# A change to a kernel

A Trainium2 kernel in Tile. Each change is traced through the code before it is run; then its result is given, and at the end why.

## The inputs

From the reference program:

~~~python
kernel_name = 'mk_adaln_d2_jaxref_r8_9d8ab7'
~~~

The reference program's inputs, by name, type and shape:

~~~text
L0_attn_x: float32 [8, 512, 128]
L0_attn_ln1_w: float32 [128]
L0_attn_ln1_b: float32 [128]
L0_attn_ln2_w: float32 [128]
L0_attn_ln2_b: float32 [128]
L0_attn_q_w: float32 [128, 128]
L0_attn_q_b: float32 [128]
L0_attn_k_w: float32 [128, 128]
L0_attn_k_b: float32 [128]
L0_attn_v_w: float32 [128, 128]
L0_attn_v_b: float32 [128]
L0_attn_o_w: float32 [128, 128]
L0_attn_o_b: float32 [128]
L0_attn_in_proj_w: float32 [128, 512]
L0_attn_conv_w: float32 [256, 4]
L0_attn_conv_b: float32 [256]
L0_attn_x_proj_w: float32 [256, 40]
L0_attn_dt_w: float32 [8, 256]
L0_attn_dt_b: float32 [256]
L0_attn_A_log: float32 [256, 16]
L0_attn_D_param: float32 [256]
L0_attn_ssm_out_w: float32 [256, 128]
L0_attn_mix_weight: float32 [128]
L0_attn_ffn_w1: float32 [128, 512]
L0_attn_ffn_b1: float32 [512]
L0_attn_ffn_w2: float32 [512, 128]
L0_attn_ffn_b2: float32 [128]
L0_ffn_Wr1: float32 [128, 32]
L0_ffn_br1: float32 [32]
L0_ffn_Wr2: float32 [32, 8]
L0_ffn_br2: float32 [8]
L0_ffn_Ws1: float32 [128, 512]
L0_ffn_bs1: float32 [512]
L0_ffn_Ws2: float32 [512, 128]
L0_ffn_bs2: float32 [128]
L0_ffn_We1: float32 [8, 128, 512]
L0_ffn_be1: float32 [8, 512]
L0_ffn_We2: float32 [8, 512, 128]
L0_ffn_be2: float32 [8, 128]
L0_c: float32 [8, 128]
L0_wmod: float32 [128, 768]
L1_attn_Wq: float32 [128, 128]
L1_attn_bq: float32 [128]
L1_attn_Wk: float32 [128, 128]
L1_attn_bk: float32 [128]
L1_attn_Wv: float32 [128, 128]
L1_attn_bv: float32 [128]
L1_ffn_W_r: float32 [128, 128]
L1_ffn_W_k: float32 [128, 128]
L1_ffn_W_v: float32 [128, 128]
L1_ffn_mu_r: float32 [128]
L1_ffn_mu_k: float32 [128]
L1_c: float32 [8, 128]
L1_wmod: float32 [128, 768]
~~~

## The kernel

This version passes the check below. Parts that the changes do not touch are left out, as marked.

~~~python
from contextlib import ExitStack
from itertools import chain
import concourse.bass as bass
import concourse.tile as tile
from concourse import mybir
from concourse._compat import with_exitstack
F32 = mybir.dt.float32
BF16 = mybir.dt.bfloat16
U32 = mybir.dt.uint32
AF = mybir.ActivationFunctionType
ALU = mybir.AluOpType
AX = mybir.AxisListType
PSUM = bass.MemoryType.PSUM
DRAM = bass.MemoryType.DRAM
P = 128
NB = 8
T = 512
NTT = T // P
C = 128
NH, HD = 16, 8
NG = NH // 4
HV = HD + 1
DI, DS, DC, DR = 256, 16, 4, 8
NDI = DI // P
NE = 8
FF = 512
NFF = FF // P
H1, D1 = 8, 16
PADS = 65 - NB
NEG = -1.0e30
EPS = 1e-5
MIX, REST, SECOND = range(3)
_VEC = [
# ... lines 34 to 38 left out
_WA = [
# ... lines 40 to 42 left out
_WB = [("qkv", 3 * C), ("r", C), ("k", C), ("v", C)]
_ROW = [("v_b", NH * HV), ("br2", NE), ("qkv_b", 3 * C)]
_CONST = [
    ("ident", P), ("centre", P), ("mean", 1), ("den", 4), ("iota", NE),
]
_MASK = [("mask", P), ("maskT", P)]
def _cols(spec):
    at, out = 0, {}
    for name, n in spec:
        out[name] = (at, at + n)
        at += n
    return out, at
VEC, NVEC = _cols(_VEC)
WA, NWA = _cols(_WA)
WB, NWB = _cols(_WB)
ROW, NROW = _cols(_ROW)
CST, NCST = _cols(_CONST)
MSK, NMSK = _cols(_MASK)
class Step(float):
    def __new__(cls, cost, lag=0.0, pe=None):
        self = super().__new__(cls, cost)
        self.lag, self.pe = lag, cost if pe is None else pe
        return self
SOON = 0.06
# ... lines 67 to 84 left out
):
    nc = tc.nc
    const = ctx.enter_context(tc.tile_pool(name="const", bufs=1))
    pmm = ctx.enter_context(tc.tile_pool(name="pmm", bufs=3, space=PSUM))
    dram = ctx.enter_context(tc.tile_pool(name="dram", bufs=2, space=DRAM))
    io = ctx.enter_context(tc.tile_pool(name="io", bufs=1))
    lnp = ctx.enter_context(tc.tile_pool(name="lnp", bufs=1))
    cst_sb = const.tile([P, NCST], F32, name="cst_sb")
    nc.sync.dma_start(out=cst_sb, in_=cst)
    vec_sb = const.tile([P, NVEC], F32, name="vec_sb")
    nc.scalar.dma_start(out=vec_sb, in_=vec)
    wa_sb = const.tile([P, NWA], F32, name="wa_sb")
    nc.scalar.dma_start(out=wa_sb, in_=wa)
    dtw_sb = const.tile([DR, DI], F32, name="dtw_sb")
    nc.gpsimd.dma_start(out=dtw_sb, in_=dtw)
    wr2_sb = const.tile([32, NE], F32, name="wr2_sb")
    nc.gpsimd.dma_start(out=wr2_sb, in_=wr2)
    row_sb = const.tile([P, NROW], F32, name="row_sb")
    nc.gpsimd.dma_start(out=row_sb, in_=row.partition_broadcast(P))
    def cv(name, j=0, n=1):
        a, _ = VEC[name]
        return vec_sb[:, a + j : a + j + n]
    def cw(name):
        a, b = WA[name]
        return wa_sb[:, a:b]
    def cc(name):
        a, b = CST[name]
        return cst_sb[:, a:b]
    def crow(name):
        a, b = ROW[name]
        return row_sb[:, a:b]
# ... lines 116 to 120 left out
    ident_b = const.tile([P, P], BF16, name="ident_b")
    nc.vector.tensor_copy(ident_b, ident)
    masks_b = const.tile([P, NMSK], BF16, name="masks_b")
    mask_b, maskT_b = (masks_b[:, a:b] for a, b in (MSK["mask"], MSK["maskT"]))
    own = const.tile([P, 10 + NG + NDI * DS + NB], F32, name="own")
# ... lines 126 to 128 left out
    omu = own[:, 4:6]
    mhalf = own[:, 6:10]
    nc.gpsimd.memset(mhalf, -0.5)
    xT = const.tile([P, NB, T], F32, name="xT")
    def mm_tile(name):
        return pmm.tile([P, 512], F32, tag="mm", name=name)
    mods = []
    with tc.tile_pool(name="modp", bufs=1) as modp:
        msk_sb = modp.tile([P, NMSK], F32, name="msk_sb")
        nc.gpsimd.dma_start(out=msk_sb, in_=msk)
        nc.vector.tensor_copy(masks_b, msk_sb)
        for l in range(2):
            wm = modp.tile([P, 6, C], F32, name=f"wm{l}")
            nc.sync.dma_start(out=wm, in_=wmod[l].rearrange("p (j c) -> p j c", j=6))
            ct = modp.tile([P, NB], F32, name=f"ct{l}")
            nc.sync.dma_start(out=ct, in_=cT[l])
            st = modp.tile([P, NB], F32, name=f"st{l}")
# ... lines 146 to 151 left out
            md = const.tile([P, 6, NB], F32, name=f"mod{l}")
# ... lines 153 to 155 left out
            for j in (2, 5):
                sg = modp.tile([P, NB], F32, name=f"sg{l}_{j}")
                nc.vector.tensor_scalar(sg, md[:, j, :], 0.0, 2.0, ALU.is_ge, ALU.mult)
                ab = modp.tile([P, NB], F32, name=f"ab{l}_{j}")
# ... lines 160 to 165 left out
    def mod(l, j, b):
        return mods[l][:, j, b : b + 1]
# ... lines 168 to 176 left out
    nc.vector.tensor_scalar(omu[:, 0:1], cv("mu_r"), -1.0, 1.0, ALU.mult, ALU.add)
    nc.vector.tensor_scalar(omu[:, 1:2], cv("mu_k"), -1.0, 1.0, ALU.mult, ALU.add)
    def weave(*parts):
        live = []
        for k, (pieces, whole, begin, end) in enumerate(parts):
            live.append([begin, k, iter(pieces), (end - begin) / whole, 0.0])
        now = 0.0
        while live:
            part = min(live, key=lambda p: (p[0] + SOON * max(0.0, p[4] - now), p[1]))
            cost = next(part[2], None)
            if cost is None:
                live.remove(part)
                continue
            part[0] += cost * part[3]
            now += getattr(cost, "pe", cost)
            part[4] = now + getattr(cost, "lag", 0.0)
    marks = []
    def mark(ins):
        marks[:] = [ins.ins]
    def paced(pieces):
        pieces, cost = iter(pieces), 0.0
        while cost is not None:
            if marks:
                with tc.issue_after(marks[0]):
                    cost = next(pieces, None)
            else:
                cost = next(pieces, None)
            if cost is not None:
                yield cost
    def alone(*parts):
        for _ in chain(*parts):
            pass
    def normalised(src, name, lane, cost=0.9, n=T, ring=mm_tile, wait=0.0):
# ... lines 210 to 213 left out
        sq = lnp.tile([P, T], F32, tag=f"ln_s{lane}", name=f"{name}_s")
        nc.scalar.activation(sq[:, :n], mps, AF.Square)
        d = lnp.tile([P, T], F32, tag=f"ln_d{lane}", name=f"{name}_d")[:, :n]
# ... lines 217 to 220 left out
        for j, (_, lo) in enumerate(blocks):
# ... lines 222 to 228 left out
        sd = lnp.tile([P, NTT], F32, tag=f"ln_r{lane}", name=f"{name}_r")
        nj = len(blocks)
        nc.vector.tensor_scalar(sd[:, :nj], vps[:, :nj], EPS, None, ALU.add)
        nc.gpsimd.tensor_tensor(sd[:, :nj], sd[:, :nj], mhalf[:, :nj], ALU.pow)
        yield Step(cost + wait, 5.0, 0.9)
        rps = ring(f"{name}_rb")
        for j, (k, lo) in enumerate(blocks):
# ... lines 236 to 244 left out
        return d
    def layernorm(dst, src, scale, bias, name, lane, cost=0.9, n=T, ring=mm_tile, wait=0.0):
        d = yield from normalised(src, name, lane, cost, n, ring, wait)
        nc.scalar.activation(dst, d, AF.Identity, bias=bias, scale=scale)
        yield Step(cost, 1.3, 0.0)
    U = T // NB
    NQ = NB // 2
    wb_sb = const.tile([P, NWB], F32, name="wb_sb")
    at2 = []
    def cwb(name):
        lo, hi = WB[name]
        return wb_sb[:, lo:hi]
    def half(k):
        return slice(U * k, U * k + U)
    def attention2(s, at):
        hT = at.tile([P, 2, T], F32, tag="pr", name=f"hT{s}", bufs=2)[:, 0, :]
        yield from layernorm(hT, xT[:, s, :], mod(1, 1, s), mod(1, 0, s), f"lnc{s}", SECOND)
        kv = at.tile([P, NB, 2, C], F32, tag="kv", name=f"kv{s}", bufs=1)
        q = at.tile([P, NQ, C], F32, tag="q2", name=f"q2_{s}", bufs=1)
        bias = crow("qkv_b").unsqueeze(1)
        for i0 in range(0, NB, 2):
            ps = mm_tile(f"kv{s}_{i0}")
            for i in range(2):
                for k in range(2):
                    nc.tensor.matmul(
                        ps[half(k), 2 * C * i : 2 * C * (i + 1)],
                        lhsT=hT[:, (i0 + i) * U : (i0 + i + 1) * U],
                        rhs=cwb("qkv")[:, C:],
                        start=True,
                        stop=True,
                    )
            nc.vector.tensor_add(
                kv[:, i0 : i0 + 2, :, :].rearrange("p i k c -> p i (k c)"),
                ps.rearrange("p (i c) -> p i c", i=2),
                bias[:, :, C:].to_broadcast([P, 2, 2 * C]),
            )
            yield Step(0.9, 0.8)
        ps = mm_tile(f"q2{s}")
        for i in range(NQ):
            for k in range(2):
                nc.tensor.matmul(
                    ps[half(k), C * i : C * (i + 1)],
                    lhsT=hT[:, (NQ * k + i) * U : (NQ * k + i + 1) * U],
                    rhs=cwb("qkv")[:, :C],
                    start=True,
                    stop=True,
                )
        nc.vector.tensor_add(
            q, ps.rearrange("p (i c) -> p i c", i=NQ), bias[:, :, :C].to_broadcast([P, NQ, C])
        )
        yield Step(0.9, 3.0)
        yield from paced(attended(s, at, q, kv))
    def attended(s, at, q, kv):
        sc = at.tile([P, NQ, NB, H1], F32, tag="sc", name=f"sc{s}", bufs=1)
        def summed(last):
            i, pr = last
            nc.vector.tensor_reduce(
                sc[:, i, :, :].rearrange("p j h -> p (j h)"),
                pr.rearrange("p j (h d) -> p (j h) d", d=D1),
                AX.X,
                ALU.add,
            )
        last = None
        for i in range(NQ):
            pr = at.tile([P, NB, C], F32, tag="pr", name=f"pr{s}_{i}", bufs=2)
# ... lines 310 to 317 left out
        scale = float(D1) ** -0.5
        s3 = [P, NQ, NB, H1]
        mx = at.tile([P, NQ, H1], F32, tag="mx", name=f"mx{s}", bufs=1)
# ... lines 321 to 324 left out
        nc.scalar.activation(sc, sc, AF.Exp, scale=scale)
        nc.scalar.activation(mx, mx, AF.Exp, scale=-scale)
        sm = at.tile([P, NQ, H1], F32, tag="sm", name=f"sm{s}", bufs=1)
# ... lines 328 to 333 left out
        ao = at.tile([P, NQ, C], F32, tag="ao", name=f"ao1_{s}", bufs=1)
        def gathered(last):
            i, pr = last
            nc.vector.tensor_reduce(ao[:, i, :], pr.rearrange("p j c -> p c j"), AX.X, ALU.add)
        last = None
        for i in range(NQ):
            pr = at.tile([P, NB, C], F32, tag="pr", name=f"pv{s}_{i}", bufs=2)
# ... lines 341 to 354 left out
        kept = dram.tile([NB, U, C], F32, tag=f"ao{s}", name=f"kept{s}", bufs=1)
# ... lines 356 to 360 left out
    def load_x(b):
        xin = io.tile([P, NTT, C], F32, tag="xio", name=f"xin{b}")
        nc.sync.dma_start(out=xin, in_=x[b].rearrange("(j p) c -> p j c", p=P))
        ps = mm_tile(f"xT{b}")
        for j in range(NTT):
            nc.tensor.transpose(ps[:, j * P : (j + 1) * P], xin[:, j, :], ident)
        nc.scalar.copy(xT[:, b, :], ps)
    with ExitStack() as l0:
        banks = l0.enter_context(ExitStack())
        psc = banks.enter_context(tc.tile_pool(name="psc", bufs=2, space=PSUM))
        pacc = banks.enter_context(tc.tile_pool(name="pacc", bufs=1, space=PSUM))
        act = l0.enter_context(tc.tile_pool(name="act", bufs=1))
        ssm = l0.enter_context(tc.tile_pool(name="ssm", bufs=2))
        wk = l0.enter_context(tc.tile_pool(name="wk", bufs=2))
        a2 = l0.enter_context(tc.tile_pool(name="a2", bufs=2))
        mpad = const.tile([P, NTT, 4, 32], F32, name="mpad")
        nc.gpsimd.memset(mpad, 0.0)
        def quadrant(i):
            return slice(32 * i, 32 * i + 32)
        def attention(b):
            h, xn = ready[b]
            va = act.tile([P, NTT, NH * HV + 32 - HV], F32, tag="va", name=f"va{b}", bufs=2)
# ... lines 383 to 400 left out
            def projections(g):
# ... lines 402 to 405 left out
                qT = act.tile([P, T], F32, tag="qT", name=f"qT{b}_{g}", bufs=2)
# ... lines 407 to 412 left out
                kT = act.tile([P, T], F32, tag="kT", name=f"kT{b}_{g}", bufs=2)
# ... lines 414 to 416 left out
            def products(name, mask, parts):
                tiles = [
                    psc.tile([P, 2, 512], F32, tag="sc", name=f"{name}_{pr}") for pr in range(2)
# ... lines 420 to 438 left out
            STEPS = ((0, 1), (2,), (3,))
            def maxima(g, step, lag=0.0):
                qT, kT = qTs[g], kTs[g]
                parts, c0 = [], 0
                for qi in STEPS[step]:
                    n = (qi + 1) * P
                    parts.append((c0, n, c0 + qi * P, qT[:, qi * P : n], kT[:, :n]))
                    c0 += n
                tiles = products(f"s{b}_{g}_{step}", mask_b, parts)
                for qi, (a, n, _, _, _) in zip(STEPS[step], parts):
                    for pr in range(2):
                        mark(
                            nc.vector.tensor_reduce(
                                mpad[:, qi, 2 * pr : 2 * pr + 2, HD : HD + 1],
                                tiles[pr][:, :, a : a + n],
                                AX.X,
                                ALU.max,
                                negate=True,
                            )
                        )
                yield Step(0.6 + 0.25 * c0 / P, 2.2 + lag)
            def shifts(g):
                ps = mm_tile(f"mT{b}_{g}")
                for qi in range(NTT):
                    nc.tensor.transpose(
                        ps[:, qi * P : (qi + 1) * P],
                        mpad[:, qi, :, :].rearrange("p i d -> p (i d)"),
                        ident,
                    )
                mark(nc.vector.tensor_add(qTs[g], qTs[g], ps))
                avs[g] = pacc.tile([P, T], F32, tag="acc", name=f"av{b}_{g}")
                yield Step(1.2, 3.0, 0.5)
            exs = {}
            def exponentials(g, step, lag):
# ... lines 473 to 481 left out
                for pr in range(2):
                    t = wk.tile([P, 2, T], F32, tag="ex", name=f"ex{b}_{g}_{step}_{pr}")
# ... lines 484 to 487 left out
            def values(g, step):
# ... lines 489 to 502 left out
                if step == len(STEPS) - 1:
                    a = act.tile([P, T], F32, tag="at", name=f"at{b}_{g}", bufs=3)
                    nc.scalar.copy(a, avs.pop(g))
                    sums[g] = a
            def projected(g):
                a = sums.pop(g)
                dps = mm_tile(f"den{b}_{g}")
                for j in range(NTT):
                    nc.tensor.matmul(
                        dps[:, 4 * j : 4 * j + 4],
                        lhsT=a[:, j * P : (j + 1) * P],
                        rhs=den_w,
                        start=True,
                        stop=True,
                    )
                rd = wk.tile([P, NTT * 4], F32, tag="rd", name=f"rd{b}_{g}")
                nc.vector.reciprocal(rd, dps[:, : NTT * 4])
                yield Step(0.9, 2.2)
                rps = mm_tile(f"rb{b}_{g}")
                for j in range(NTT):
                    for i in range(4):
                        nc.tensor.matmul(
                            rps[quadrant(i), j * P : (j + 1) * P],
                            lhsT=rd[:, 4 * j + i : 4 * j + i + 1].to_broadcast([P, 32]),
                            rhs=ident,
                            start=True,
                            stop=True,
                        )
                mark(nc.vector.tensor_mul(a, a, rps))
                yield Step(0.9, 2.2)
                sums[g] = a
                if g % 2 == 0:
                    return
                ps = mm_tile(f"ao{b}_{g}")
                for k in (g - 1, g):
                    nc.tensor.matmul(
                        ps,
                        lhsT=cw("o")[:, k * C : (k + 1) * C],
                        rhs=sums.pop(k),
                        start=(k == g - 1),
                        stop=(k == g),
                    )
                if g == 1:
                    ao = wk.tile([P, T], F32, tag="th", name=f"ao_sb{b}")
                    nc.scalar.activation(ao, ps, AF.Identity, bias=ob_a, scale=alpha)
                    nc.gpsimd.tensor_add(h, h, ao)
                else:
                    nc.vector.scalar_tensor_tensor(h, ps, alpha, h, op0=ALU.mult, op1=ALU.add)
                yield 1.8
            def one(pieces, lag=0.0):
                for cost in pieces:
                    yield Step(cost, max(lag, getattr(cost, "lag", 0.0)))
                    break
# ... lines 556 to 558 left out
            for g in range(NG):
# ... lines 560 to 574 left out
                if g + 1 < NG:
                    yield from maxima(g + 1, len(STEPS) - 1, 0.8)
                yield from others
            yield from projected(NG - 1)
        def ssm_inputs(b, xn):
            xc, zs = [], []
            for c in range(NDI):
                ps = mm_tile(f"xs{b}_{c}")
# ... lines 583 to 585 left out
                t = act.tile([P, T], F32, tag=f"xc{c}", name=f"xc{b}_{c}")
# ... lines 587 to 600 left out
            for c in range(NDI):
# ... lines 602 to 609 left out
                t = act.tile([P, T], F32, tag=f"zs{c}", name=f"zs{b}_{c}")
# ... lines 611 to 624 left out
            xd = wk.tile([80, T], F32, tag="xd", name=f"xd_sb{b}", bufs=1)
            nc.scalar.copy(xd, ps[:80, :])
            yield Step(1.7, 1.5)
            bc = dram.tile([2, DS, T], F32, tag="bc", name=f"bc{b}")
# ... lines 629 to 631 left out
            for c in range(NDI):
# ... lines 633 to 640 left out
                e = wk.tile([P, T], F32, tag="th", name=f"dte{b}_{c}")
                nc.scalar.activation(e, ps, AF.Abs, bias=cv("dt_b", c))
                nc.scalar.activation(e, e, AF.Exp, scale=-1.0)
                u = act.tile([P, T], F32, tag=f"dt{c}", name=f"dtu{b}_{c}")
                nc.scalar.activation(u, ps, AF.Relu, bias=cv("dt_b", c))
                w = act.tile([P, T], F32, tag=f"dtx{c}", name=f"dtw{b}_{c}")
# ... lines 647 to 659 left out
        def ssm_scan(b, h, xc, zs, bc, dt, dtx):
            NN = 2
            units = [(n0, c) for n0 in range(0, DS, NN) for c in range(NDI)]
            das, bcs, summed = {}, {}, []
            def decays(n0, c):
                da = ssm.tile([P, NN, T], F32, tag="da", name=f"da{b}_{n0}_{c}", bufs=4)
                for n in range(NN):
                    nc.scalar.activation(
                        da[:, n, :], dt[c], AF.Exp, scale=A_sb[:, c, n0 + n : n0 + n + 1]
                    )
                das[n0, c] = da
            def add(n0, c, hs):
                y = xc[c]
                if n0 == 0:
                    nc.vector.scalar_tensor_tensor(
                        y, y, cv("D", c), hs[:, 0, :], op0=ALU.mult, op1=ALU.add
                    )
                    nc.gpsimd.tensor_add(y, y, hs[:, 1, :])
                else:
                    nc.vector.tensor_add(hs[:, 0, :], hs[:, 0, :], hs[:, 1, :])
                    nc.gpsimd.tensor_add(y, y, hs[:, 0, :])
            decays(*units[0])
            for u, (n0, c) in enumerate(units):
                if c == 0:
                    bcs = [
                        ssm.tile([P, NN, T], F32, tag=f"bc{k}", name=f"bc{b}_{n0}_{k}")
# ... lines 686 to 694 left out
                hs = ssm.tile([P, NN, T], F32, tag="hs", name=f"hs{b}_{n0}_{c}", bufs=3)
# ... lines 696 to 717 left out
            for c in range(NDI):
# ... lines 719 to 724 left out
                )
            nc.vector.scalar_tensor_tensor(h, ps, beta, h, op0=ALU.mult, op1=ALU.add)
            yield 1.0
        def head(b):
            load_x(b)
            yield Step(0.5, 1.5)
            h = act.tile([P, T], F32, tag="h", name=f"h{b}", bufs=3)
            yield from layernorm(h, xT[:, b, :], mod(0, 1, b), mod(0, 0, b), f"lna{b}", MIX)
            xn = act.tile([P, T], F32, tag="xn", name=f"xn{b}", bufs=2)
            yield from layernorm(xn, h, cv("ln1_w"), cv("ln1_b"), f"ln1{b}", MIX)
            ready[b] = (h, xn)
        def tail(b, h):
            h2 = wk.tile([P, T], F32, tag="tr", name=f"h2{b}", bufs=1)
            yield from layernorm(h2, h, cv("ln2_w"), cv("ln2_b"), f"ln2{b}", REST, 1.4, wait=1.6)
            hid = []
            for m in range(NFF):
                ps = mm_tile(f"f1{b}_{m}")
                nc.tensor.matmul(
                    ps, lhsT=cw("f1")[:, m * P : (m + 1) * P], rhs=h2, start=True, stop=True
                )
                t = wk.tile([P, T], F32, tag="hid", name=f"hid{b}_{m}", bufs=4)
                nc.scalar.activation(t, ps, AF.Gelu, bias=cv("ffn_b1", m))
                hid.append(t)
            yield Step(3.4, 2.5)
            ps = mm_tile(f"f2{b}")
            for m in range(NFF):
                nc.tensor.matmul(
                    ps,
                    lhsT=cw("f2")[:, m * C : (m + 1) * C],
                    rhs=hid[m],
                    start=(m == 0),
                    stop=(m == NFF - 1),
                )
            nc.vector.scalar_tensor_tensor(h, ps, cv("ffn_b2"), h, op0=ALU.add, op1=ALU.add)
            nc.vector.scalar_tensor_tensor(
                xT[:, b, :], h, mod(0, 2, b), xT[:, b, :], op0=ALU.mult, op1=ALU.add
            )
            yield Step(3.4, 2.5)
            hm = act.tile([P, T], F32, tag="hm", name=f"hm{b}")
            yield from layernorm(
                hm, xT[:, b, :], mod(0, 4, b), mod(0, 3, b), f"lnb{b}", REST, 1.4, wait=1.6
            )
            yield from routing(b, hm)
        def routing(b, hm):
            ps = mm_tile(f"r1{b}")
            nc.tensor.matmul(ps[:32, :], lhsT=cw("r1"), rhs=hm, start=True, stop=True)
            r1 = wk.tile([32, T], F32, tag="tr", name=f"r1_sb{b}", bufs=1)
# ... lines 772 to 783 left out
            def wide(t):
                return t.unsqueeze(2).to_broadcast(sh)
            def over(t):
                return t.unsqueeze(1).to_broadcast(sh)
            lg = wk.tile(sh, F32, tag="lg", name=f"lg_sb{b}", bufs=1)
# ... lines 789 to 791 left out
            st = wk.tile([P, 6, NTT], F32, tag="rst", name=f"rst{b}")
# ... lines 793 to 800 left out
            top = wk.tile(sh, F32, tag="top", name=f"top{b}", bufs=1)
            ti = wk.tile(sh, U32, tag="ti", name=f"ti{b}", bufs=1)
# ... lines 803 to 805 left out
            tf = wk.tile(sh, F32, tag="tf", name=f"tf{b}", bufs=1)
# ... lines 807 to 814 left out
            we = wk.tile(sh, F32, tag="we", name=f"we{b}")
# ... lines 816 to 821 left out
        def dispatch(b, we):
            ps = mm_tile(f"wT{b}")
            for j in range(NTT):
                nc.tensor.transpose(ps[:NE, j * P : (j + 1) * P], we[:, j, :], ident)
            wT = wk.tile([NE, T], F32, tag="tr", name=f"wT_sb{b}", bufs=1)
            nc.scalar.copy(wT, ps[:NE, :])
            wd = dram.tile([NE, T], F32, tag="wd", name=f"wd{b}")
            nc.sync.dma_start(out=wd, in_=wT)
            return wd
        def experts(b, hm, we):
            acc = wk.tile([P, T], F32, tag="moe", name=f"moe{b}", bufs=1)
            wd = None
            for e in range(NE + 1):
                we1 = wk.tile([P, FF], F32, tag="we1", name=f"we1{b}_{e}")
                nc.sync.dma_start(out=we1, in_=w1[:, e, :])
                we2 = wk.tile([P, NFF, C], F32, tag="we2", name=f"we2{b}_{e}")
                nc.sync.dma_start(out=we2, in_=w2[:, e, :, :])
                hid = []
                for m in range(NFF):
                    ps = mm_tile(f"e1{b}_{e}_{m}")
                    nc.tensor.matmul(
                        ps, lhsT=we1[:, m * P : (m + 1) * P], rhs=hm, start=True, stop=True
                    )
                    t = wk.tile([P, T], F32, tag="hid", name=f"eh{b}_{e}_{m}", bufs=4)
                    nc.scalar.activation(t, ps, AF.Silu, bias=cv("b1", e * NFF + m))
                    hid.append(t)
                yield Step(3.4, 2.6)
                if e == 1:
                    wd = dispatch(b, we)
                    yield 0.5
                if e:
                    wb = wk.tile([P, T], F32, tag="wb", name=f"wb{b}_{e}")
                    nc.sync.dma_start(out=wb, in_=wd[e - 1 : e, :].partition_broadcast(P))
                ps = mm_tile(f"e2{b}_{e}")
                for m in range(NFF):
                    nc.tensor.matmul(
                        ps,
                        lhsT=we2[:, m, :],
                        rhs=hid[m],
                        start=(m == 0),
                        stop=(m == NFF - 1),
                    )
                if e:
                    nc.vector.scalar_tensor_tensor(
                        wb, ps, cv("b2", e), wb, op0=ALU.add, op1=ALU.mult
                    )
                    nc.gpsimd.tensor_add(acc, acc, wb)
                else:
                    nc.vector.tensor_scalar(acc, ps, cv("b2", 0), None, ALU.add)
                yield Step(3.4, 0.8)
            nc.vector.scalar_tensor_tensor(
                xT[:, b, :], acc, mod(0, 5, b), xT[:, b, :], op0=ALU.mult, op1=ALU.add
            )
        ready, inputs, routed = {}, {}, {}
        nc.sync.dma_start(out=wb_sb, in_=wb)
        def finish(b, h):
            yield from tail(b, h)
            yield from experts(b, *routed.pop(b))
        def some(pieces, n):
            for _ in range(n):
                cost = next(pieces, None)
                if cost is None:
                    break
                yield cost
        def after(b):
            yield from ssm_inputs(b, ready[b][1])
        BEGUN = 7
        ahead = attention(0)
        alone(head(0), after(0), some(ahead, BEGUN))
        with tc.manual_schedule(engines={mybir.EngineType.PE, mybir.EngineType.Activation, mybir.EngineType.DVE}):
            behind = None
            for b in range(NB):
                h = ready[b][0]
                parts = [(ahead, 64.3, 0.0, 1.0)]
                parts.append((paced(ssm_scan(b, h, *inputs.pop(b))), 19.3, 0.0, 0.83))
                if b + 1 < NB:
                    parts.append((head(b + 1), 9.5, 0.1, 0.55))
                if b >= 2:
                    parts.append((attention2(b - 2, a2), 23.4, 0.0, 1.0))
                if b + 1 < NB:
                    parts.append((after(b + 1), 9.8, 0.8, 0.97))
                    ahead = attention(b + 1)
                    parts.append((some(ahead, BEGUN), 7.3, 0.85, 1.0))
                if behind:
                    parts.append((behind, 92.0, 0.0, 1.0))
                weave(*parts)
                behind = finish(b, h)
            banks.close()
            pl1 = l0.enter_context(tc.tile_pool(name="pl1", bufs=5, space=PSUM))
            def l1_tile(name):
                return pl1.tile([P, 512], F32, tag="mm", name=name)
            LAST = NB - 1
            def halves_of(pool, tag, name, bufs):
                t = pool.tile([P, 2, T], F32, tag=tag, name=name, bufs=bufs)
                return t[:, 0, :], t[:, 1, :]
            def kept2(name):
                t = wk.tile([P, 2, T], F32, tag="ex", name=name)
                return t.rearrange("p k t -> p (k t)").rearrange("p (i k u) -> p i k u", k=2, u=U)
            now, past = kept2("now"), kept2("past")
            x7, x0 = (
                act.tile([P, T], F32, tag=f"xc{k}", name=f"xz{k}").rearrange(
                    "p (i u) -> p i u", u=U
                )
                for k in range(2)
            )
            nc.vector.memset(past[:, :, 1, 0:1], 0.0)
            gate = own[:, 10 + NG + NDI * DS :]
            nc.vector.tensor_scalar(gate, mods[1][:, 5, :], 0.5, None, ALU.mult)
            def eights(i):
                return xT[:, i, :].rearrange("p (u s) -> p s u", s=NB)
            def rows(t):
                return t.rearrange("(u s) c -> u s c", s=NB)
            def mixed_channels(name, n, cur, prev, t, r):
                for k, mu in enumerate(("mu_r", "mu_k")):
                    tk = t[k] if len(cur.shape) == 2 else t[k].rearrange(
                        "p (a b) -> p a b", a=cur.shape[1]
                    )
                    nc.scalar.activation(tk, prev, AF.Identity, scale=omu[:, k : k + 1])
                    nc.vector.scalar_tensor_tensor(
                        tk, cur, cv(mu), tk, op0=ALU.mult, op1=ALU.add
                    )
                yield 0.9
                ps = l1_tile(f"ck{name}")[:, :n]
                nc.tensor.matmul(ps, lhsT=cwb("k"), rhs=t[1], start=True, stop=True)
                nc.vector.tensor_scalar(t[1], ps, 0.0, None, ALU.max)
                nc.scalar.activation(t[1], t[1], AF.Square)
                ps = l1_tile(f"cr{name}")[:, :n]
                nc.tensor.matmul(ps, lhsT=cwb("r"), rhs=t[0], start=True, stop=True)
                nc.scalar.activation(r, ps, AF.Tanh, scale=0.5)
                yield 1.8
                ps = l1_tile(f"cv{name}")[:, :n]
                nc.tensor.matmul(ps, lhsT=cwb("v"), rhs=t[1], start=True, stop=True)
                nc.vector.scalar_tensor_tensor(r, r, 1.0, ps, op0=ALU.add, op1=ALU.mult)
                yield 0.9
            def stored(name, r, n, o, outs):
                ps = l1_tile(f"oT{name}")
                for j in range(n):
                    nc.tensor.transpose(
                        ps[:, j * P : (j + 1) * P], r[:, j * P : (j + 1) * P], ident
                    )
                nc.scalar.copy(o[:, :n, :], ps[:, : n * P].rearrange("p (j c) -> p j c", c=C))
                for k in range(2):
                    nc.sync.dma_start(out=outs[k], in_=o[half(k), :n, :])
            def late(tag, name):
                return act.tile([P, T], F32, tag=tag, name=name)
            def fetched(i0):
                two = halves_of(ssm, "bc0", f"ai{i0}", 2)
                for i, ai in zip((i0, i0 + 1), two):
                    ai = ai.rearrange("p (j c) -> p j c", c=C)
                    for s in range(LAST):
                        nc.sync.dma_start(out=ai[half(s % 2), s // 2, :], in_=at2[s][i])
                    fetch[i] = ai
            fetch = {}
            def mixing(i, lane):
                N = LAST * U
                M = N - U
                ai = fetch.pop(i)
                xa, hp = (t[:, :N] for t in halves_of(ssm, "da", f"xa{i}", 4))
                ps = l1_tile(f"aoT{i}")
                for j in range(LAST // 2):
                    nc.tensor.transpose(ps[:, j * P : (j + 1) * P], ai[:, j, :], ident)
                nc.tensor.transpose(ps[:, N - U : N], ai[:U, LAST // 2, :], ident[:U, :U])
                nc.vector.scalar_tensor_tensor(
                    xa.rearrange("p (s u) -> p s u", u=U),
                    ps[:, :N].rearrange("p (s u) -> p s u", u=U),
                    mod(1, 2, i),
                    eights(i)[:, :LAST, :],
                    op0=ALU.mult,
                    op1=ALU.add,
                )
                yield 0.9
                yield from layernorm(
                    hp, xa, mod(1, 4, i), mod(1, 3, i), f"lnd{i}", lane, 0.9, N, l1_tile
                )
                nc.scalar.copy(x0[:, i, :], xa[:, :U])
                nc.scalar.copy(now[:, i, 1, :], hp[:, :U])
                nc.scalar.copy(past[:, i, 0, :], hp[:, N - U :])
                t = [v[:, :M] for v in halves_of(ssm, "hs", f"mix{i}", 3)]
                r = late(f"zs{i % 2}", f"rg{i}")[:, :M]
                yield from mixed_channels(i, M, hp[:, U:], hp[:, :M], t, r)
                nc.vector.scalar_tensor_tensor(
                    r, r, gate[:, i : i + 1], xa[:, U:], op0=ALU.mult, op1=ALU.add
                )
                yield 0.9
                o = late(f"dt{i % 2}", f"xout{i}").rearrange("p (j c) -> p j c", c=C)
                stored(
                    i, r, M // P, o, [rows(out[i])[:, 1 + k : LAST : 2, :] for k in range(2)]
                )
                yield 0.9
            def pair(i, lanes):
                both = [mixing(i + k, lanes[k]) for k in range(2)]
                for k in range(2):
                    yield next(both[k])
                if i + 2 < NB:
                    fetched(i + 2)
                while both:
                    for m in both[:]:
                        cost = next(m, None)
                        if cost is None:
                            both.remove(m)
                        else:
                            yield cost
            def through(sp):
                yield from attention2(sp, a2)
                fetched(0)
            SHARE = 4
            weave(
                (behind, 92.0, 0.0, 1.0),
                (
                    chain(through(LAST - 1), *(pair(i, (MIX, SECOND)) for i in range(0, SHARE, 2))),
                    23.4 + 11.7 * SHARE, 0.0, 1.0,
                ),
            )
            def wide(j):
                return mods[1][:, j, :].unsqueeze(2).to_broadcast([P, NB, U])
            def closing():
                ps = l1_tile("aoT_z")
                for j in range(NQ):
                    nc.tensor.transpose(ps[:, j * P : (j + 1) * P], at2[LAST][:, j, :], ident)
                def queries(t):
                    return t.rearrange("p (k j) u -> p j k u", k=2)
                nc.vector.tensor_mul(
                    queries(x7), ps.rearrange("p (j k u) -> p j k u", k=2, u=U), queries(wide(2))
                )
                nc.vector.tensor_add(
                    x7, x7, xT.rearrange("p i (u s) -> p i u s", s=NB)[:, :, :, LAST]
                )
                yield 0.9
                d = yield from normalised(
                    x7.rearrange("p i u -> p (i u)"), "lnz", SECOND, 0.9, T, l1_tile
                )
                d = d.rearrange("p (i u) -> p i u", u=U)
                nc.vector.tensor_mul(d, d, wide(4))
                nc.vector.tensor_add(now[:, :, 0, :], d, wide(3))
                nc.scalar.copy(past[:, :, 1, 1:], now[:, :, 0, : U - 1])
                yield 0.9
            def closed(k):
                four = slice(NQ * k, NQ * (k + 1))
                def flat(t):
                    return t[:, four].rearrange("p i k u -> p (i k u)")
                t = halves_of(ssm, "hs", f"mix_z{k}", 3)
                r = late(f"zs{k}", f"rg_z{k}")
                yield from mixed_channels(f"_z{k}", T, flat(now), flat(past), t, r)
                r3 = r.rearrange("p (i c) -> p i c", i=NQ)
                nc.vector.tensor_mul(
                    r3, r3, gate[:, four].unsqueeze(2).to_broadcast([P, NQ, 2 * U])
                )
                for j, x in enumerate((x7, x0)):
# ... lines 1070 to 1072 left out
                o = late(f"dt{k}", f"xout_z{k}").rearrange("p (j c) -> p j c", c=C)
                stored(
                    f"_z{k}", r, NQ, o,
                    [
                        out[four].rearrange("i (u s) c -> u s i c", s=NB)[:, s]
# ... lines 1078 to 1081 left out
            weave(
                (attention2(LAST, a2), 23.4, 0.0, 1.0),
                *(
                    (pair(i, (MIX, REST)), 23.4, 0.15 + 0.45 * k, 0.7 + 0.45 * k)
                    for k, i in enumerate(range(SHARE, NB, 2))
# ... lines 1087 to 1090 left out
def _pad_heads(w, n=32):
    import numpy as np
    out = np.zeros(w.shape[:-1] + (NH, n), w.dtype)
    out[..., :HD] = w.reshape(w.shape[:-1] + (NH, HD))
    return out.reshape(w.shape[:-1] + (NH * n,))
def _columns(v):
    return v.reshape(-1, P).T
def _rows(w):
    return w.reshape(-1, P, w.shape[-1]).transpose(1, 0, 2).reshape(P, -1)
def _constants():
    import numpy as np
    c = np.zeros((P, NCST), np.float32)
    def put(name, a):
        lo, hi = CST[name]
        c[: a.shape[0], lo:hi] = a
    at = np.arange(P)
# ... lines 1107 to 1110 left out
    put("iota", np.tile(np.arange(NE), (P, 1)))
    return c
def _masks():
    import numpy as np
    at = np.arange(P)
    m = np.where(at[None, :] > at[:, None], NEG, 0.0).astype(np.float32)
    return np.concatenate([m, m.T], axis=1)
def _laid_out(g):
    import numpy as np
    def cat(spec, parts):
        out = np.concatenate([parts[name] for name, _ in spec], axis=1)
        assert out.shape[1] == sum(n for _, n in spec)
        return np.ascontiguousarray(out)
# ... lines 1124 to 1157 left out
    wb = cat(_WB, {
        "qkv": np.concatenate([g["L1_attn_Wq"].T, g["L1_attn_Wk"].T, g["L1_attn_Wv"].T], axis=1),
        "r": g["L1_ffn_W_r"].T, "k": g["L1_ffn_W_k"].T, "v": g["L1_ffn_W_v"].T,
    })
# ... lines 1162 to 1180 left out
def kernel(**inputs):
# ... lines 1182 to 1188 left out
    for name, a in laid.items():
        arrays[f"in_{name}_dram"] = a
        args.append(
            nc.dram_tensor(
# ... lines 1193 to 1195 left out
    args.append(nc.dram_tensor("out_0_dram", (NB, T, C), F32, kind="ExternalOutput").ap())
# ... lines 1197 to 1201 left out
~~~

## The check

Each version is built for the chip and then run in the instruction-level simulator with its race detector on. The run must end, and the outputs must be finite and agree with the reference within bounds. A version can fail by a data race, a semaphore race, a deadlock, NaN or inf, wrong values, a read of memory that it has not written, or a refusal by the build. The simulator fills memory that was never written with NaN and refuses most reads of bytes that still belong to an earlier tile. Tile gives a tile its slot at its first write; tiles of one tag take their slots in the order in which the code first writes them, while other ready work may be reordered; a deadlock over slots is found when the kernel is built.

## Change 1, to the kernel above

~~~diff
--- before.py
+++ after.py
@@ -576,6 +576,7 @@
                     yield from maxima(g + 1, len(STEPS) - 1, 0.8)
                 yield from others
             yield from projected(NG - 1)
+            joined[b] = joined.get(b, 0) + 1
         def ssm_inputs(b, xn):
             xc, zs = [], []
             for c in range(NDI):
@@ -724,6 +725,7 @@
                     stop=(c == NDI - 1),
                 )
             nc.vector.scalar_tensor_tensor(h, ps, beta, h, op0=ALU.mult, op1=ALU.add)
+            joined[b] = joined.get(b, 0) + 1
             yield 1.0
         def head(b):
             load_x(b)
@@ -742,7 +744,11 @@
                 nc.tensor.matmul(
                     ps, lhsT=cw("f1")[:, m * P : (m + 1) * P], rhs=h2, start=True, stop=True
                 )
-                t = wk.tile([P, T], F32, tag="hid", name=f"hid{b}_{m}", bufs=4)
+                if b < NB - 1:
+                    t = wk.tile([P, T], F32, tag="hid", name=f"hid{b}_{m}", bufs=4)
+                else:
+                    tag = ("dt0", "dt1", "dtx0", "dtx1")[m]
+                    t = act.tile([P, T], F32, tag=tag, name=f"hid{b}_{m}")
                 nc.scalar.activation(t, ps, AF.Gelu, bias=cv("ffn_b1", m))
                 hid.append(t)
             yield Step(3.4, 2.5)
@@ -760,7 +766,7 @@
                 xT[:, b, :], h, mod(0, 2, b), xT[:, b, :], op0=ALU.mult, op1=ALU.add
             )
             yield Step(3.4, 2.5)
-            hm = act.tile([P, T], F32, tag="hm", name=f"hm{b}")
+            hm = act.tile([P, T], F32, tag="hm" if b < NB - 1 else "zs0", name=f"hm{b}")
             yield from layernorm(
                 hm, xT[:, b, :], mod(0, 4, b), mod(0, 3, b), f"lnb{b}", REST, 1.4, wait=1.6
             )
@@ -873,10 +879,17 @@
                 xT[:, b, :], acc, mod(0, 5, b), xT[:, b, :], op0=ALU.mult, op1=ALU.add
             )
         ready, inputs, routed = {}, {}, {}
+        joined = {}
+        done = [False] * NB
         nc.sync.dma_start(out=wb_sb, in_=wb)
         def finish(b, h):
+            while b not in joined or joined[b] < 2:
+                yield Step(0.3, 1.0, 0.0)
             yield from tail(b, h)
+            while b and not done[b - 1]:
+                yield Step(0.3, 1.0, 0.0)
             yield from experts(b, *routed.pop(b))
+            done[b] = True
         def some(pieces, n):
             for _ in range(n):
                 cost = next(pieces, None)
@@ -889,70 +902,74 @@
         ahead = attention(0)
         alone(head(0), after(0), some(ahead, BEGUN))
         with tc.manual_schedule(engines={mybir.EngineType.PE, mybir.EngineType.Activation, mybir.EngineType.DVE}):
-            behind = None
-            for b in range(NB):
+            behind, LAST = None, NB - 1
+            for b in range(LAST):
                 h = ready[b][0]
                 parts = [(ahead, 64.3, 0.0, 1.0)]
                 parts.append((paced(ssm_scan(b, h, *inputs.pop(b))), 19.3, 0.0, 0.83))
-                if b + 1 < NB:
-                    parts.append((head(b + 1), 9.5, 0.1, 0.55))
+                parts.append((head(b + 1), 9.5, 0.1, 0.55))
                 if b >= 2:
-                    parts.append((attention2(b - 2, a2), 23.4, 0.0, 1.0))
-                if b + 1 < NB:
-                    parts.append((after(b + 1), 9.8, 0.8, 0.97))
-                    ahead = attention(b + 1)
-                    parts.append((some(ahead, BEGUN), 7.3, 0.85, 1.0))
+                    parts.append((attention2(b - 2, a2), 23.4, 0.03, 1.0))
+                parts.append((after(b + 1), 9.8, 0.8, 0.97))
+                ahead = attention(b + 1)
+                parts.append((some(ahead, BEGUN), 7.3, 0.85, 1.0))
                 if behind:
                     parts.append((behind, 92.0, 0.0, 1.0))
                 weave(*parts)
                 behind = finish(b, h)
-            banks.close()
-            pl1 = l0.enter_context(tc.tile_pool(name="pl1", bufs=5, space=PSUM))
+            pl1 = []
             def l1_tile(name):
-                return pl1.tile([P, 512], F32, tag="mm", name=name)
-            LAST = NB - 1
+                if not pl1:
+                    assert joined[LAST] == 2
+                    banks.close()
+                    pl1.append(l0.enter_context(tc.tile_pool(name="pl1", bufs=5, space=PSUM)))
+                return pl1[0].tile([P, 512], F32, tag="mm", name=name)
+            SHARE = 4
             def halves_of(pool, tag, name, bufs):
                 t = pool.tile([P, 2, T], F32, tag=tag, name=name, bufs=bufs)
                 return t[:, 0, :], t[:, 1, :]
-            def kept2(name):
-                t = wk.tile([P, 2, T], F32, tag="ex", name=name)
-                return t.rearrange("p k t -> p (k t)").rearrange("p (i k u) -> p i k u", k=2, u=U)
-            now, past = kept2("now"), kept2("past")
-            x7, x0 = (
-                act.tile([P, T], F32, tag=f"xc{k}", name=f"xz{k}").rearrange(
-                    "p (i u) -> p i u", u=U
-                )
-                for k in range(2)
-            )
-            nc.vector.memset(past[:, :, 1, 0:1], 0.0)
+            kept2 = {}
+            def begun():
+                for name in ("now", "past"):
+                    t = wk.tile([P, 2, T], F32, tag="ex", name=name)
+                    kept2[name] = t.rearrange("p k t -> p (k t)").rearrange(
+                        "p (i k u) -> p i k u", k=2, u=U
+                    )
+                for k, name in enumerate(("x7", "x0")):
+                    t = act.tile([P, T], F32, tag=f"xc{k}", name=name)
+                    kept2[name] = t.rearrange("p (i u) -> p i u", u=U)
+                nc.vector.memset(kept2["past"][:, :, 1, 0:1], 0.0)
+                nc.vector.tensor_scalar(gate, mods[1][:, 5, :], 0.5, None, ALU.mult)
+                kept2["w"] = act.tile([P, 4, C], F32, tag="at", name="wmix", bufs=3)
+                for k, name in enumerate(("r", "k")):
+                    for j, mu in enumerate((cv(f"mu_{name}"), omu[:, k : k + 1])):
+                        nc.scalar.activation(
+                            kept2["w"][:, 2 * k + j, :], cwb(name), AF.Identity, scale=mu
+                        )
             gate = own[:, 10 + NG + NDI * DS :]
-            nc.vector.tensor_scalar(gate, mods[1][:, 5, :], 0.5, None, ALU.mult)
             def eights(i):
                 return xT[:, i, :].rearrange("p (u s) -> p s u", s=NB)
             def rows(t):
                 return t.rearrange("(u s) c -> u s c", s=NB)
-            def mixed_channels(name, n, cur, prev, t, r):
-                for k, mu in enumerate(("mu_r", "mu_k")):
-                    tk = t[k] if len(cur.shape) == 2 else t[k].rearrange(
-                        "p (a b) -> p a b", a=cur.shape[1]
-                    )
-                    nc.scalar.activation(tk, prev, AF.Identity, scale=omu[:, k : k + 1])
-                    nc.vector.scalar_tensor_tensor(
-                        tk, cur, cv(mu), tk, op0=ALU.mult, op1=ALU.add
-                    )
-                yield 0.9
+            def mixed_channels(name, n, cur, prev, kk, r):
+                def product(k, ps):
+                    for j, rhs in enumerate((cur, prev)):
+                        nc.tensor.matmul(
+                            ps, lhsT=kept2["w"][:, 2 * k + j, :], rhs=rhs,
+                            start=(j == 0), stop=(j == 1),
+                        )
                 ps = l1_tile(f"ck{name}")[:, :n]
-                nc.tensor.matmul(ps, lhsT=cwb("k"), rhs=t[1], start=True, stop=True)
-                nc.vector.tensor_scalar(t[1], ps, 0.0, None, ALU.max)
-                nc.scalar.activation(t[1], t[1], AF.Square)
+                product(1, ps)
+                nc.vector.tensor_scalar(kk, ps, 0.0, None, ALU.max)
+                nc.scalar.activation(kk, kk, AF.Square)
                 ps = l1_tile(f"cr{name}")[:, :n]
-                nc.tensor.matmul(ps, lhsT=cwb("r"), rhs=t[0], start=True, stop=True)
+                product(0, ps)
                 nc.scalar.activation(r, ps, AF.Tanh, scale=0.5)
-                yield 1.8
+                yield Step(2.7, 1.6)
                 ps = l1_tile(f"cv{name}")[:, :n]
-                nc.tensor.matmul(ps, lhsT=cwb("v"), rhs=t[1], start=True, stop=True)
+                nc.tensor.matmul(ps, lhsT=cwb("v"), rhs=kk, start=True, stop=True)
                 nc.vector.scalar_tensor_tensor(r, r, 1.0, ps, op0=ALU.add, op1=ALU.mult)
-                yield 0.9
+                yield Step(0.9, 0.6)
             def stored(name, r, n, o, outs):
                 ps = l1_tile(f"oT{name}")
                 for j in range(n):
@@ -963,7 +980,7 @@
                 for k in range(2):
                     nc.sync.dma_start(out=outs[k], in_=o[half(k), :n, :])
             def late(tag, name):
-                return act.tile([P, T], F32, tag=tag, name=name)
+                return act.tile([P, T], F32, tag=tag, name=name, bufs=2)
             def fetched(i0):
                 two = halves_of(ssm, "bc0", f"ai{i0}", 2)
                 for i, ai in zip((i0, i0 + 1), two):
@@ -975,7 +992,10 @@
             def mixing(i, lane):
                 N = LAST * U
                 M = N - U
-                ai = fetch.pop(i)
+                while i not in fetch or lane in lanes:
+                    yield Step(0.3, 1.0, 0.0)
+                lanes.add(lane)
+                ai = fetch[i]
                 xa, hp = (t[:, :N] for t in halves_of(ssm, "da", f"xa{i}", 4))
                 ps = l1_tile(f"aoT{i}")
                 for j in range(LAST // 2):
@@ -989,52 +1009,53 @@
                     op0=ALU.mult,
                     op1=ALU.add,
                 )
-                yield 0.9
+                if i % 2 and i + 3 < NB:
+                    fetched(i + 3)
+                yield Step(0.9, 1.8, 0.5)
                 yield from layernorm(
                     hp, xa, mod(1, 4, i), mod(1, 3, i), f"lnd{i}", lane, 0.9, N, l1_tile
                 )
-                nc.scalar.copy(x0[:, i, :], xa[:, :U])
-                nc.scalar.copy(now[:, i, 1, :], hp[:, :U])
-                nc.scalar.copy(past[:, i, 0, :], hp[:, N - U :])
-                t = [v[:, :M] for v in halves_of(ssm, "hs", f"mix{i}", 3)]
-                r = late(f"zs{i % 2}", f"rg{i}")[:, :M]
-                yield from mixed_channels(i, M, hp[:, U:], hp[:, :M], t, r)
+                lanes.remove(lane)
+                nc.scalar.copy(kept2["x0"][:, i, :], xa[:, :U])
+                nc.scalar.copy(kept2["now"][:, i, 1, :], hp[:, :U])
+                nc.scalar.copy(kept2["past"][:, i, 0, :], hp[:, N - U :])
+                kk = ssm.tile([P, 2, T], F32, tag="hs", name=f"kk{i}", bufs=3)[:, 0, :M]
+                r = late("qT", f"rg{i}")[:, :M]
+                yield from mixed_channels(i, M, hp[:, U:], hp[:, :M], kk, r)
                 nc.vector.scalar_tensor_tensor(
                     r, r, gate[:, i : i + 1], xa[:, U:], op0=ALU.mult, op1=ALU.add
                 )
-                yield 0.9
-                o = late(f"dt{i % 2}", f"xout{i}").rearrange("p (j c) -> p j c", c=C)
+                yield Step(0.3, 1.0, 0.0)
+                o = late("kT", f"xout{i}").rearrange("p (j c) -> p j c", c=C)
                 stored(
                     i, r, M // P, o, [rows(out[i])[:, 1 + k : LAST : 2, :] for k in range(2)]
                 )
-                yield 0.9
-            def pair(i, lanes):
-                both = [mixing(i + k, lanes[k]) for k in range(2)]
-                for k in range(2):
-                    yield next(both[k])
-                if i + 2 < NB:
-                    fetched(i + 2)
-                while both:
-                    for m in both[:]:
-                        cost = next(m, None)
-                        if cost is None:
-                            both.remove(m)
-                        else:
-                            yield cost
+                yield Step(0.6)
+            lanes = set()
             def through(sp):
+                while not done[sp]:
+                    yield Step(0.3, 1.0, 0.0)
                 yield from attention2(sp, a2)
-                fetched(0)
-            SHARE = 4
+                begun()
+                for i in range(0, 4, 2):
+                    fetched(i)
+            h = ready[LAST][0]
             weave(
+                (ahead, 64.3, 0.0, 0.86),
+                (paced(ssm_scan(LAST, h, *inputs.pop(LAST))), 19.3, 0.0, 0.74),
+                (attention2(LAST - 2, a2), 23.4, 0.03, 0.8),
                 (behind, 92.0, 0.0, 1.0),
-                (
-                    chain(through(LAST - 1), *(pair(i, (MIX, SECOND)) for i in range(0, SHARE, 2))),
-                    23.4 + 11.7 * SHARE, 0.0, 1.0,
+                (finish(LAST, h), 92.0, 0.87, 1.85),
+                (through(LAST - 1), 23.4, 1.02, 1.3),
+                *(
+                    (mixing(i, (MIX, SECOND)[i % 2]), 11.0, 1.33 + 0.13 * i, 1.6 + 0.13 * i)
+                    for i in range(SHARE)
                 ),
             )
             def wide(j):
                 return mods[1][:, j, :].unsqueeze(2).to_broadcast([P, NB, U])
             def closing():
+                x7, now, past = kept2["x7"], kept2["now"], kept2["past"]
                 ps = l1_tile("aoT_z")
                 for j in range(NQ):
                     nc.tensor.transpose(ps[:, j * P : (j + 1) * P], at2[LAST][:, j, :], ident)
@@ -1059,18 +1080,20 @@
                 four = slice(NQ * k, NQ * (k + 1))
                 def flat(t):
                     return t[:, four].rearrange("p i k u -> p (i k u)")
-                t = halves_of(ssm, "hs", f"mix_z{k}", 3)
-                r = late(f"zs{k}", f"rg_z{k}")
-                yield from mixed_channels(f"_z{k}", T, flat(now), flat(past), t, r)
+                kk = ssm.tile([P, 2, T], F32, tag="hs", name=f"kk_z{k}", bufs=3)[:, 0, :]
+                r = late("qT", f"rg_z{k}")
+                yield from mixed_channels(
+                    f"_z{k}", T, flat(kept2["now"]), flat(kept2["past"]), kk, r
+                )
                 r3 = r.rearrange("p (i c) -> p i c", i=NQ)
                 nc.vector.tensor_mul(
                     r3, r3, gate[:, four].unsqueeze(2).to_broadcast([P, NQ, 2 * U])
                 )
-                for j, x in enumerate((x7, x0)):
+                for j, x in enumerate((kept2["x7"], kept2["x0"])):
                     r2 = r3[:, :, j * U : (j + 1) * U]
                     nc.vector.tensor_add(r2, r2, x[:, four])
                 yield 0.9
-                o = late(f"dt{k}", f"xout_z{k}").rearrange("p (j c) -> p j c", c=C)
+                o = late("kT", f"xout_z{k}").rearrange("p (j c) -> p j c", c=C)
                 stored(
                     f"_z{k}", r, NQ, o,
                     [
@@ -1079,11 +1102,14 @@
                     ],
                 )
                 yield 0.9
+            def plain(pieces):
+                for cost in pieces:
+                    yield float(cost)
             weave(
-                (attention2(LAST, a2), 23.4, 0.0, 1.0),
+                (plain(attention2(LAST, a2)), 23.4, 0.0, 1.0),
                 *(
-                    (pair(i, (MIX, REST)), 23.4, 0.15 + 0.45 * k, 0.7 + 0.45 * k)
-                    for k, i in enumerate(range(SHARE, NB, 2))
+                    (plain(mixing(i, (MIX, REST)[i % 2])), 11.0, 0.1 + 0.4 * (k // 2), 0.5 + 0.4 * (k // 2))
+                    for k, i in enumerate(range(SHARE, NB))
                 ),
             )
             alone(closing())
~~~

### Trace

1. Hunks in order.
 - `attention` and `ssm_scan`: each adds one to `joined[b]`.
 - `tail`: for b = 7 the four `hid` tiles take act tags `dt0`, `dt1`, `dtx0`, `dtx1`, and `hm` takes `zs0`.
 - `finish`: two wait loops, and `done[b]`.
 - Main loop: stops at b = 6.
 - `l1_tile`: closes `banks` (psc, pacc) at its first call and opens pl1.
 - `begun`: makes now/past (`ex`), x7/x0 (`xc0`, `xc1`), wmix (`at`), and the gate.
 - `mixed_channels`: two accumulating matmuls with scaled weights replace the mixing on ACT and DVE.
 - `late`: bufs=2, now on `qT` and `kT`.
 - `mixing`: waits on `fetch` and `lanes`, and calls `fetched(i + 3)`.
 - The last weaves are regrouped. `closing` and `closed` read `kept2`; `plain` strips lags.

2. Names. `joined`, `done`, `LAST` and `kept2` are closures assigned before any generator that reads them runs: `joined = {}` stands ahead of `alone(...)`, and `behind, LAST = None, NB - 1` ahead of the loop. `gate` is assigned after `def begun` but before the weave that calls it. `lanes = set()` precedes that weave too. `fetch = {}` stays. No name is unbound.

3. Do the wait loops end while building? For b = 0..6, `finish(b)` is first resumed one weave after `attention(b)` and `ssm_scan(b)` ran out, so `joined[b]` is 2 at once. `done[b-1]` is true because the weave before drained `behind`. In the big weave `finish(7)` spins on `joined[7]`, with steps of 0.3 × 0.98/92 = 0.0032. `weave` picks the smallest key and each spin raises the spinner's key, so attention 7 is still served. `through(6)` spins on `done[6]`, set by `behind`, which depends on neither. Each `mixing` spins on `fetch`, filled by `through`. The waits form a chain with no cycle.

4. Does `assert joined[LAST] == 2` hold, and are psc and pacc finished? The first `l1_tile` call is in a mixing, after `fetched(0)`, which follows `done[6]` and all of attention2(6). Attention 7 is paced to 0.86 and the scan to 0.74. The largest printed lag, 5.0, adds 0.06 × 5 = 0.3 to a key, giving 1.16 against 1.33 for mixing 0. Through also cannot end much before 1.3. Banks: pmm 3 + psc 2 tiles of 2 + pacc 1 = 8; afterwards 3 + 5 = 8. This rests on the weights 64.3 and 19.3 being close to the real sums, partly in left-out lines; the old loop used the same weights.

5. Borrowed tags under the fixed order of PE, ACT and DVE: is any new tile first written before the old one's last access is emitted?
 - `dt0..dtx1` (one slot each): last held by ssm 7. `tail(7)` starts only when `joined[7]` is 2, after the scan's final `scalar_tensor_tensor(h, ps, beta...)`. All four hid tiles are then read by the f2 matmuls in the next piece of the same generator.
 - `zs0`: its scan readers are likewise emitted before that increment.
 - `hm`: hm6 stays alive in experts 6, while hm7 is elsewhere, so the single slot is uncontended.
 - `ex`, `xc`, `at`: `begun` follows attention2(6), hence follows attention 7 and scan 7 by step 4. wmix is [P, 4, 128], the 512 columns of the old `at` tile.

6. `tr` has one slot, and tail 7 now overlaps experts 6. Could `dispatch(6)` write wT6 between h2 of 7 and its f1 reads, locking PE against ACT? `dispatch` runs at e == 1. Seven later experts of 6.8 each, about 48 of the 92, still follow it, so it falls near 0.45. Tail 7 starts at 0.87 or later. Afterwards h2, r1 and wT of 7 come from one generator in order. `moe`, `we1`, `we2`, `wb` and wk's `hid` are held apart by `while b and not done[b - 1]`.

7. LN lanes (one slot per tag). Big weave: attention2(5) and then `through` use SECOND, and the mixings get MIX and SECOND only after `through` fetched. Finish 7 uses REST after tail 6's REST. Among mixings, `lane in lanes` keeps 0 and 2 apart until `lanes.remove(lane)`, placed after the layernorm's last activation. Final weave: MIX and REST, with attention2(7) on SECOND. No lane is shared by two live norms.

8. Rings within the mixings. Starts are 1.33, 1.46, 1.59, 1.72. r lives from the Tanh to the transposes, costs 2.7 + 0.9 + 0.3 = 3.9 of 11, about 0.1 of 0.27. With spacing 0.13 one or two r's live at once, against two `qT` slots. `kk` has three `hs` slots. `da` has four slots for four mixings; each xa is last read at the gate step. Later, 4 and 5 run together, and 6 and 7 start at 0.5 where the pair ends. Should a third Tanh have to wait, the older r's remaining accesses are on PE and DVE, and its kk Square precedes that Tanh on ACT; this helps only if those accesses do not stand behind work that needs that Tanh or later ACT work.

9. `bc0`: `fetched(0)` and `fetched(2)` fill two slots. `fetched(4)`, from mixing 1, comes after its transposes and needs mixing 0's too; mixing 0 starts 0.13 earlier. `fetched(6)` from mixing 3 needs 2 and 3 in the same way. The DMAs go to SP, so PE, ACT and DVE are not held up behind them. Mixings 4..7 find their entries present. `at2[s]` for s = 0..6 exists once attention2(6) ends; the appending line is left out.

10. Values. Old: W applied to mu·cur + (1−mu)·prev. New: lhsT rows scaled by `cv(f"mu_{name}")` for cur and by omu for prev, summed in one group with `start=(j == 0)`. The partition of `cwb` is the input channel, so the per-partition scale is the right axis. The Trainium skill's PSUM page has the first matmul of a group clear the written bits and later ones accumulate; the two are adjacent in one bank. Columns: 384 in mixing, 512 in closed, within one bank. `flat(now)` is a contiguous run.

11. First writers. `now[:, i, 1]`, `past[:, i, 0]` and x0 come from mixings 0..7; `now[:, :, 0]`, x7 and `past[..., 1:]` come from `closing`; the memset covers past's column 0. wmix's four blocks are written in `begun` before any mixing. `eights(i)` for i ≤ 3 needs xT of finished batches; 7 is read after the big weave drained `finish(7)`. Nothing unwritten is read.

12. Weighing. No fault was found. The riskiest access is reuse of `ex`, `xc` and the psc/pacc banks inside the same weave as attention 7. It is closed by `while not done[sp]` together with the 0.86 pacing, and by the assertion for the banks. The remaining risk is a slot deadlock from an unlucky interleave. The forecast is a pass.

Verdict before the run: it passes the check (chance of passing: 85 in 100).

### Result

The version passed the check. It also gave the right result on a Trainium2 chip.

## Why change 1 passed

A near version deadlocked:

~~~text
DeadlockException: Deadlock detected!
Tile ai6_11595 (needed by I-11596, InstDMACopy from kernel.py::989) is waiting for a slot of tag 'bc0' of pool 'ssm' (bufs=2); all of that tag's slots are held by ai2_11325, ai4_11352.
Tile we17_8_11674 (needed by I-11675, InstDMACopy from kernel.py::842) is waiting for a slot of tag 'we1' of pool 'wk' (bufs=2); all of that tag's slots are held by we17_6_11494, we17_7_11567.
Tile lnd2_d_11480 (needed by I-11481, InstTensorCopy from kernel.py::217) is waiting for a slot of tag 'ln_d0' of pool 'lnp' (bufs=1); all of that tag's slots are held by lnd0_d_11422.
[cut]
~~~

From that version to this one:

~~~diff
--- before.py
+++ after.py
@@ -993,6 +993,7 @@
                 N = LAST * U
                 M = N - U
-                while i not in fetch:
+                while i not in fetch or lane in lanes:
                     yield Step(0.3, 1.0, 0.0)
+                lanes.add(lane)
                 ai = fetch[i]
                 xa, hp = (t[:, :N] for t in halves_of(ssm, "da", f"xa{i}", 4))
@@ -1009,5 +1010,4 @@
                     op1=ALU.add,
                 )
-                opened[i] = True
                 if i % 2 and i + 3 < NB:
                     fetched(i + 3)
@@ -1016,4 +1016,5 @@
                     hp, xa, mod(1, 4, i), mod(1, 3, i), f"lnd{i}", lane, 0.9, N, l1_tile
                 )
+                lanes.remove(lane)
                 nc.scalar.copy(kept2["x0"][:, i, :], xa[:, :U])
                 nc.scalar.copy(kept2["now"][:, i, 1, :], hp[:, :U])
@@ -1031,5 +1032,5 @@
                 )
                 yield Step(0.6)
-            opened = {}
+            lanes = set()
             def through(sp):
                 while not done[sp]:
~~~

The easiest break was the layernorm scratch shared by mixings. `lnp` has `bufs=1`, and `normalised` writes tags such as `f"ln_d{lane}"`. `mixing(i, (MIX, SECOND)[i % 2])` puts 0 and 2 on one lane, 1 and 3 on the other. Their windows overlap: mixing 0 spans 1.33 to 1.60, mixing 2 starts at 1.59, and lag can push 0 later still.

The near version guarded only `while i not in fetch`. Its message names the pair: `lnd2_d_11480` waits for tag `ln_d0`, held by `lnd0_d_11422`. The code explains it: PE, ACT and DVE follow the woven order, so a first write of mixing 2 placed ahead of an access that mixing 0 still needs can block the engine that must free the slot. The exact cycle is cut from the message. The `bc0` and `we1` waits are likely consequences.

Here `or lane in lanes` holds mixing 2 back. `lanes.add(lane)` follows the test with no yield between, and `lanes.remove(lane)` runs only after `yield from layernorm(...)`, whose last read of `d` is the `AF.Identity` activation. Each lane thus has one norm open among the mixings, and its last read is emitted before the next first write. The deciding rule, one slot per tag under a fixed engine order, comes from the code and the message.

The trace in hindsight. Step 7 decided it: it quoted `lane in lanes` and placed `lanes.remove(lane)` after the last activation, which is exactly what the near run lacked. Step 12 ranked the `ex`, `xc` and bank reuse as riskiest, while the near run broke on the lane scratch. Steps 4 and 8 rested partly on pacing estimates, step 4 also on sums in left-out lines. The pass settles, for this emission order, the assertion, the `qT` ring and the `bc0` order in step 9.

To carry over. When generators woven under a fixed engine order share single-slot scratch by a lane index, check that a guard admits the next user only after the previous user's last read is emitted; planned start times that barely overlap do not ensure it.
